# A change to a kernel

A Trainium2 kernel in raw Bass. Each change is traced through the code before it is run; then its result is given, and at the end why.

## The inputs

From the reference program:

~~~python
kernel_name = 'mk_perceiver_d1_seqx_r8_b17c1d'
~~~

The reference program's inputs, by name, type and shape:

~~~text
x: float32 [2, 128, 128]
ctx_1024: float32 [2, 2048, 128]
L0_xattn_Wq: float32 [128, 128]
L0_xattn_bq: float32 [128]
L0_xattn_Wk: float32 [128, 128]
L0_xattn_bk: float32 [128]
L0_xattn_Wv: float32 [128, 128]
L0_xattn_bv: float32 [128]
L0_xattn_Wo: float32 [128, 128]
L0_xattn_bo: float32 [128]
L0_attn_qkv_w: float32 [384, 128]
L0_attn_proj_w: float32 [128, 128]
L0_attn_proj_b: float32 [128]
L0_attn_slopes: float32 [16]
L0_ffn_keys: float32 [16, 128]
L0_ffn_w1: float32 [16, 512, 128]
L0_ffn_b1: float32 [16, 512]
L0_ffn_w2: float32 [16, 128, 512]
L0_ffn_b2: float32 [16, 128]
L0_ffn_rw: float32 [16, 128]
L0_ffn_rb: float32 [16]
~~~

## The kernel

This version passes the check below. Parts that the changes do not touch are left out, as marked.

~~~python
import math
import numpy as np
import concourse.bass as bass
from concourse import mybir
from contextlib import ExitStack
B, S, D, H = 2, 128, 128, 16
DK = D // H
CTX = 2048
E, F, TOP = 16, 512, 4
FC = F // 128
NK = CTX // 128
PAIRS = H // 2
GH = 4
NG = H // GH
HALF = 64
M_ROWS = 3
TERM0 = 16
TERMS = [(0, 0), (0, 1), (0, 2), (1, 0), (1, 1), (2, 0)]
K_RUNS = [(0, 3), (3, 2), (5, 1)]
SCALE = DK ** -0.5
LN_EPS = 1e-5
CLIP = 1e-12
MAX_BIAS = 8.0
ONES2 = 0x3F803F80
def build(nc, x, ctxT, wq, wk, wv, wo, bqk, bv, bo, qkvw, projw, projb, slopes,
          keysT, w1, b1, w2, b2, rwT, rb, ident_in, blocks_in, rot_in, dist_in, tri_in, quart_in, sumrow_in, sel3_in, out):
    fp32, bf16, i32 = mybir.dt.float32, mybir.dt.bfloat16, mybir.dt.int32
    ALU, ACT, AX = mybir.AluOpType, mybir.ActivationFunctionType, mybir.AxisListType
    with ExitStack() as es:
        def sb(name, shape, dt=fp32):
            return es.enter_context(nc.sbuf_tensor(name, shape, dt))
        def sem(name):
            return es.enter_context(nc.semaphore(name))
# ... lines 34 to 37 left out
        rot = sb("rot", [128, 2, DK])
        dist = sb("dist", [128, 128])
        tri = sb("tri", [128, E, E])
        quart = sb("quart", [128, GH])
        sumrow = sb("sumrow", [128, GH])
        xs = sb("xs", [128, B, D])
        cT = sb("cT", [128, B, CTX])
        wqs, wks, wvs, wos = (sb(n, [128, 128]) for n in ("wqs", "wks", "wvs", "wos"))
        qkvs = sb("qkvs", [128, 3 * D])
        projs = sb("projs", [128, D])
        cols = sb("cols", [128, 2])
        bvB, boB, pbB, slB = (sb(n, [128, w]) for n, w in (("bvB", D), ("boB", D), ("pbB", D), ("slB", H)))
        w1s = sb("w1s", [128, E * F])
        b1s = sb("b1s", [128, E * FC])
        b2s = sb("b2s", [E, D])
        keys_s, rw_s = sb("keys_s", [128, E]), sb("rw_s", [128, E])
        rb_s = sb("rb_s", [1, E])
        kst = sb("kst", [128, B, PAIRS, CTX], bf16)
        kf = sb("kf", [128, CTX])
        kr = sb("kr", [128, 2, 1024])
        kmx = sb("kmx", [128, B * H])
        vau = sb("vau", [128, B * NK, H, DK + 1])
        qst = sb("qst", [128, PAIRS, 2, B * S], bf16)
        qf = sb("qf", [128, B * S])
        qr = sb("qr", [128, B * S])
        qp = sb("qp", [128, len(TERMS), B * S], bf16)
        NE = 4
        ex = sb("ex", [128, NE, 512])
        mx2 = sb("mx2", [128, B, H, 2])
        mx = sb("mx", [128, B, H])
        ngm = sb("ngm", [128, GH])
        ngr = sb("ngr", [128, GH])
        mpad = sb("mpad", [128, 2, GH // 2, 128], bf16)
        oS = sb("oS", [128, B, 512])
# ... lines 72 to 74 left out
        mv = sb("mv", [128, B, 2])
        rstd = sb("rstd", [128, B])
        xn = sb("xn", [128, B, D])
        xT = sb("xT", [128, B * S])
        rec = sb("rec", [128, B, H])
        cn = sb("cn", [128, B, D])
# ... lines 81 to 115 left out
        parts_d = nc.dram_tensor("parts_d", [2 * B, 2, 3, DK * PAIRS, 1024], bf16).ap()
        qparts_d = nc.dram_tensor("qparts_d", [2, len(TERMS), DK * PAIRS, B * S], bf16).ap()
        kflat = kst[:].rearrange("p b r k -> p (b r k)").bitcast(fp32)
        w2s = kflat[:, 0:E * FC * D].rearrange("p (n d) -> p n d", d=D)
        sc = [kflat[:, 10240 + 2048 * i:12288 + 2048 * i].rearrange("p (h k) -> p h k", h=H) for i in range(B)]
        pT = [cT[:, b, :].rearrange("p (h k) -> p h k", h=H) for b in range(B)]
        cflat = cT[:].rearrange("p b k -> p (b k)")
        rope = [kflat[:, 8192 + 512 * n:8704 + 512 * n].rearrange("p (b n) -> p b n", b=B) for n in range(3)]
        rankw = [kflat[:, 10240 + 512 * n:10752 + 512 * n].rearrange("p (b e f) -> p b e f", b=B, e=E) for n in range(2)]
        kq = ex[:, 0:B, :].rearrange("p b (h k) -> p b h k", h=GH)
        xsq = qsq
        yT = kflat[:, 12288:12544]
        fe, fC = kr[:, 0, 0:512], kr[:, 0, 512:1024]
        kp = w1s[:, 0:6144].bitcast(bf16).rearrange("p (n t k) -> p n t k", n=2 * B, t=3)
        ksq = ex[:].rearrange("p n k -> p (n k)").bitcast(bf16).rearrange("p (n k) -> p n k", n=2 * NG)
        kfs = [kf[:], w1s[:, 6144:8192]]
        alibi = kf[:].rearrange("p (h k) -> p h k", h=H)
        hid = [cflat[:, 1024 * i:1024 * (i + 1)].rearrange("p (f t) -> p f t", f=FC) for i in range(4)]
        ps = es.enter_context(nc.psum_tensor("ps", [128, 8, 512], fp32))
        d_x, d_w, d_wq, d_wv, d_q, d_wt, d_w2, d_out, d_const, d_bl, d_bv = (sem("d_" + n) for n in (
            "x", "w", "wq", "wv", "q", "wt", "w2", "out", "const", "bl", "bv"))
        d_c = [sem(f"d_c{n}") for n in range(2 * B)]
        d_kb = [sem(f"d_kb{n}") for n in range(2 * B)]
        d_kd = [sem(f"d_kd{n}") for n in range(2 * B)]
        d_qd = sem("d_qd")
        d_fg, d_fc, d_fs = sem("d_fg"), sem("d_fc"), sem("d_fs")
        s = {n: sem("s_" + n) for n in (
            "dve", "pool", "act", "pe", "init", "rstd", "xn", "xT", "xTc", "q", "qf", "qparts", "kproj", "kfe", "kcast", "kr", "kparts",
            "ksq", "kn", "kmx", "v", "vau", "unitA", "redA", "mpad", "mT", "mrow", "scB", "exp", "pv",
            "blk", "kmxT", "ones", "v2", "zb", "va", "selb", "wp3", "w3c", "xe", "nrm", "redn", "lowa", "okc", "tab", "alibi", "qkv", "rope", "qkT", "qkTc", "s2", "sc2", "ex2", "pT", "pTd", "pTa",
            "pv2", "cn2", "gprep", "lgt", "lgs", "rex", "wts", "wTp", "wTc", "up", "gelu", "wb", "mul", "down", "y", "yc", "yt",
            "f_C", "f_Cc", "f_sc", "f_ex", "f_max", "f_pv", "f_add", "f_end", "f_clr",
            "oS", "oT", "bnd", "low", "cnt", "flag", "cn", "cnT", "cnTc", "o", "x1")}
        block = es.enter_context(nc.Block())
        def units():
            return [(8 * g + GH * f + j, g // NG, GH * (g % NG) + j, f)
                    for g in range(B * NG) for f in range(2) for j in range(GH)]
        UNITS = units()
        def turn_bank(g):
            return 7 if g <= NG else 6
        N_CONST = 17
        LEAD = 2
        LAG = 2
# ... lines 159 to 161 left out
        def bad_rows(eng):
            eng.wait_ge(s["flag"], 1)
            return eng.value_load(flag[0:1, 0:1], min_val=0, max_val=128)
# ... lines 165 to 183 left out
        def _(sp):
            sp.dma_start(wks[:], wk).then_inc(d_w, 16)
            sp.dma_start(cT[:, 0, 0:1024], ctxT[0, :, 0:1024]).then_inc(d_c[0], 16)
            sp.dma_start(xs[:], x.rearrange("b s d -> s b d")).then_inc(d_x, 16)
            sp.dma_start(cols[:, 0:2], bqk).then_inc(d_w, 16)
            sp.dma_start(ident[:], ident_in).then_inc(d_x, 16)
            sp.dma_start(wqs[:], wq).then_inc(d_wq, 16)
            sp.dma_start(cT[:, 0, 1024:CTX], ctxT[0, :, 1024:CTX]).then_inc(d_c[1], 16)
            sp.dma_start(cT[:, 1, 0:1024], ctxT[1, :, 0:1024]).then_inc(d_c[2], 16)
            sp.dma_start(wvs[:], wv).then_inc(d_wv, 16)
            sp.dma_start(cT[:, 1, 1024:CTX], ctxT[1, :, 1024:CTX]).then_inc(d_c[3], 16)
            def parts_out(n):
                sp.wait_ge(s["kparts"], n + 1)
                for a in range(2):
                    sp.dma_start(parts_d[n, a].rearrange("t r n -> r t n"), kp[HALF * a:HALF * a + HALF, n]).then_inc(d_kd[n], 16)
            def stack(n):
                b, k0 = n // 2, 1024 * (n % 2)
                sp.wait_ge(s["ones"], n + 1)
                sp.wait_ge(d_kd[n], 32)
                for a in range(2):
                    for t0, m in K_RUNS:
                        r0 = HALF * a + TERM0 + DK * t0
                        sp.dma_start(kst[r0:r0 + DK * m, b, :, k0:k0 + 1024],
                                     parts_d[n, a, 0:m].rearrange("t (d p) n -> (t d) p n", d=DK)).then_inc(d_kb[n], 16)
            sp.wait_ge(s["qparts"], 1)
            for a in range(2):
                sp.dma_start(qparts_d[a].rearrange("t r n -> r t n"), qp[HALF * a:HALF * a + HALF]).then_inc(d_qd, 16)
            parts_out(0)
            sp.wait_ge(s["init"], 1)
            sp.wait_ge(d_qd, 32)
            for a in range(2):
                r0 = HALF * a + TERM0
                sp.dma_start(qst[r0:HALF * a + HALF, :, a, :],
                             qparts_d[a].rearrange("t (d p) n -> (t d) p n", d=DK)).then_inc(d_q, 16)
            for n in range(2 * B):
                if n + 1 < 2 * B:
                    parts_out(n + 1)
                stack(n)
            for n in range(2 * B):
                sp.wait_ge(d_kd[n], 32)
            for n in range(4):
                sp.dma_start(w1s[:, n * E * F // 4:(n + 1) * E * F // 4], w1[:, n * E * F // 4:(n + 1) * E * F // 4])\
                    .then_inc(d_wt, 16)
            clip_moves(sp)
# ... lines 228 to 234 left out
        def _(pool):
            chain = [0]
            def link(ins):
                chain[0] += 1
                ins.then_inc(s["pool"], 1)
                pool.wait_ge(s["pool"], chain[0])
            def rstds(n):
                pool.wait_ge(s["rstd"], 2 * n + 1)
                pool.tensor_tensor(rstd[:], rstd[:], expo[:, 0:B], ALU.pow).then_inc(s["rstd"], 1)
            pool.dma_start(blocks[:], blocks_in).then_inc(d_bl, 16)
            pool.dma_start(bvB[:], bv.broadcast_to([128, D])).then_inc(d_bv, 16)
            def ones(n):
                pool.memset(kst[:, n // 2, :, 1024 * (n % 2):1024 * (n % 2) + 1024].bitcast(i32), ONES2).then_inc(s["ones"], 1)
# ... lines 248 to 255 left out
            link(pool.memset(vau[:, :, :, DK:DK + 1], 1.0))
            pool.sem_inc(s["init"], 1)
            for n in range(B * NK // 4):
                if n == 0:
                    pool.wait_ge(d_bv, 16)
                pool.wait_ge(s["va"], n + 1)
                v4 = vau[:, 4 * n:4 * n + 4, :, 0:DK]
                pool.tensor_tensor(v4, v4, bvB[:].rearrange("p (h d) -> p h d", h=H).unsqueeze(1).broadcast_to([128, 4, H, DK]),
                                   ALU.add).then_inc(s["vau"], 1)
            pool.wait_ge(s["nrm"], 1)
            n32 = nrm[:].rearrange("p b h -> p (b h)")
            pool.tensor_tensor(n32, n32, expo[:, 32:64], ALU.pow).then_inc(s["nrm"], 1)
            for dst, src in ((wos[:], wo), (boB[:], bo.broadcast_to([128, D])), (qkvs[:], qkvw), (projs[:], projw),
                             (pbB[:], projb.broadcast_to([128, D])), (slB[:], slopes.broadcast_to([128, H])),
                             (rot[:], rot_in), (dist[:], dist_in), (tri[:], tri_in), (quart[:], quart_in), (sumrow[:], sumrow_in),
                             (b1s[:], b1), (b2s[:], b2), (keys_s[:], keysT), (rw_s[:], rwT), (rb_s[:], rb), (sel3[:], sel3_in)):
                pool.dma_start(dst, src).then_inc(d_const, 16)
            pool.wait_ge(d_const, 16 * N_CONST)
            link(pool.tensor_scalar(sl8[:], slB[:], MAX_BIAS, None, ALU.mult))
            pool.wait_ge(s["kparts"], 2 * B)
            link(pool.tensor_tensor(alibi, dist[:].unsqueeze(1).broadcast_to([128, H, 128]),
                                    sl8[:].unsqueeze(2).broadcast_to([128, H, 128]), ALU.mult))
            link(pool.memset(neg[:], -1.0))
            link(pool.tensor_scalar(gk[:], keys_s[:], 2.0, None, ALU.mult))
            link(pool.tensor_tensor(gk[:], gk[:], rw_s[:], ALU.add))
            link(pool.tensor_tensor(ksq2[:], keys_s[:], keys_s[:], ALU.mult))
            pool.sem_inc(s["tab"], 1)
            rstds(1)
            rstds(2)
        @block.vector
        def _(dve):
            chain = [0]
            def link(ins):
                chain[0] += 1
                ins.then_inc(s["dve"], 1)
                dve.wait_ge(s["dve"], chain[0])
            def layer_norm(n):
                for b in range(B):
                    last = dve.bn_stats(st[:, b, :], xs[:, b, :])
                link(last)
                for b in range(B):
                    last = dve.bn_aggr(mv[:, b, :], st[:, b, :])
                link(last)
                dve.tensor_scalar(rstd[:], mv[:, :, 1], LN_EPS, None, ALU.add).then_inc(s["rstd"], 1)
                dve.wait_ge(s["rstd"], 2 * n + 2)
                for b in range(B):
                    last = dve.tensor_scalar(xn[:, b, :], xs[:, b, :], mv[:, b, 0:1], rstd[:, b:b + 1],
                                             ALU.subtract, ALU.mult)
                last.then_inc(s["xn"], 1)
                dve.wait_ge(s["xT"], n + 1)
                dve.tensor_copy(xT[:], ps[:, 7, 0:B * S]).then_inc(s["xTc"], 1)
            dve.memset(qst[:].bitcast(i32), 0).then_inc(s["init"], 1)
            dve.wait_ge(d_x, 32)
            link(dve.tensor_copy(identb[:], ident[:]))
            layer_norm(0)
            dve.wait_ge(d_w, 16 * 2)
            dve.wait_ge(s["q"], 1)
            link(dve.tensor_scalar(qf[:], ps[:, 7, 0:B * S], cols[:, 0:1], None, ALU.add))
            link(dve.tensor_copy(qp[:, 0:3, :], qf[:].unsqueeze(1).broadcast_to([128, 3, B * S])))
            link(dve.tensor_tensor(qr[:], qf[:], qp[:, 0, :], ALU.subtract))
            link(dve.tensor_copy(qp[:, 3:5, :], qr[:].unsqueeze(1).broadcast_to([128, 2, B * S])))
            dve.tensor_tensor(qp[:, 5, :], qr[:], qp[:, 3, :], ALU.subtract).then_inc(s["qparts"], 1)
            dve.wait_ge(d_bl, 16)
            dve.tensor_copy(blocksb[:], blocks[:]).then_inc(s["blk"], 1)
            for n in range(2 * B):
                kn = kfs[n // 2][:, 1024 * (n % 2):1024 * (n % 2) + 1024]
                if n >= 2:
                    dve.wait_ge(s["kparts"], n - 1)
                dve.wait_ge(s["kfe"], 2 * (n + 1))
                link(dve.tensor_tensor(kr[:, n % 2], kn, kp[:, n, 0, :], ALU.subtract))
                link(dve.tensor_copy(kp[:, n, 1, :], kr[:, n % 2]))
                dve.tensor_tensor(kp[:, n, 2, :], kr[:, n % 2], kp[:, n, 1, :], ALU.subtract).then_inc(s["kparts"], 1)
            def norms_max():
                dve.wait_ge(s["kn"], 1)
                dve.tensor_reduce(out=kmx[:].rearrange("p (b h) -> p b h", b=B), in_=ps[:, 6, :].rearrange("p (b c h) -> p b h c", b=B, h=H),
                                  axis=AX.X, op=ALU.max).then_inc(s["kmx"], 1)
                dve.wait_ge(s["kmx"], 1)
                dve.memset(ps[:, 6, :], 0.0).then_inc(s["zb"], 1)
                dve.tensor_tensor(qsq[:], qf[:], qf[:], ALU.mult)
                dve.tensor_scalar(blbk[:], blocks[:], cols[:, 1:2], None, ALU.mult)
            def norms_over_all():
                dve.wait_ge(s["kmxT"], 1)
                link(dve.tensor_reduce(out=kmaxc[:], in_=ps[0:B * H, 7, 0:128], axis=AX.X, op=ALU.max))
                dve.tensor_scalar(kbc[:], kmaxc[:].broadcast_to([B * H, 128]), 1.02, None, ALU.mult).then_inc(s["bnd"], 1)
            def bound_terms():
                dve.wait_ge(s["bnd"], 2)
                bnd = [ps[:, 7, 256 + B * H * t:256 + B * H * (t + 1)].rearrange("p (b h) -> p b h", b=B) for t in range(3)]
                link(dve.tensor_copy(sumq[:], bnd[0]))
                link(dve.tensor_copy(qbk[:], bnd[2]))
                dve.tensor_tensor(nrm[:], sumq[:], bnd[1], ALU.mult).then_inc(s["nrm"], 1)
                dve.wait_ge(s["nrm"], 1)
                dve.memset(ps[:, 7, :], 0.0).then_inc(s["zb"], 1)
            def maxima(n):
# ... lines 349 to 353 left out
                if u % 8 == 7:
                    g = u // 8
                    hs = slice(GH * (g % NG), GH * (g % NG) + GH)
                    dve.wait_ge(s["redA"], u + 1)
                    link(dve.tensor_tensor(mx[:, b, hs], mx2[:, b, hs, 0], mx2[:, b, hs, 1], ALU.max))
                    link(dve.tensor_scalar(ngm[:], mx[:, b, hs], -1.0, None, ALU.mult))
                    if g == 0:
                        dve.wait_ge(s["init"], 2)
                    m = mpad[:, g % 2].rearrange("p r (a c) -> p (r a) c", a=2)
                    link(dve.tensor_copy(m[:, :, 0], ngm[:]))
                    link(dve.tensor_tensor(ngr[:], ngm[:], m[:, :, 0], ALU.subtract))
                    link(dve.tensor_copy(m[:, :, 1], ngr[:]))
                    dve.tensor_tensor(m[:, :, 2], ngr[:], m[:, :, 1], ALU.subtract).then_inc(s["mpad"], 1)
            def rows(g):
                b, r = g // NG, 2 * (g % NG)
                dve.wait_ge(s["mT"], g + 1)
                for a in range(2):
                    last = dve.tensor_copy(
                        qst[HALF * a:HALF * a + M_ROWS, r:r + 2, a, b * S:(b + 1) * S],
                        ps[HALF * a:HALF * a + M_ROWS, turn_bank(g), 0:128].bitcast(bf16).rearrange("p (r n) -> p r n", r=2))
                last.then_inc(s["mrow"], 1)
            def normalise(b, bank, before):
                dve.wait_ge(s["oT"], before + b + 1)
                o = ps[:, bank, :].rearrange("p (n g c) -> p n g c", n=NG, g=GH)
                r4 = rec[:, b, :].rearrange("p (n g) -> p n g", n=NG)
                link(dve.reciprocal(r4, o[:, :, :, DK]))
                dve.tensor_tensor(cn[:, b, :].rearrange("p (n g d) -> p n g d", n=NG, g=GH), o[:, :, :, 0:DK],
                                  r4.unsqueeze(3).broadcast_to([128, NG, GH, DK]), ALU.mult).then_inc(s["cn"], 1)
            def sums(b):
                dve.wait_ge(s["pv"], NK * NG * (b + 1))
                dve.tensor_copy(oS[:, b, :], ps[:, 6 + b, :]).then_inc(s["oS"], 1)
# ... lines 385 to 398 left out
            dve.wait_ge(s["nrm"], 2)
            link(dve.tensor_tensor(low[:], qbk[:], nrm[:], ALU.subtract))
            link(dve.tensor_tensor(low[:], low[:], mx[:], ALU.subtract))
            dve.sem_inc(s["lowa"], 1)
            for b in range(B):
# ... lines 404 to 410 left out
            dve.wait_ge(s["cnt"], 2)
            dve.tensor_scalar(flag[:], ps[0:1, 7, 0:1], -1.0, 128.0, ALU.mult, ALU.add).then_inc(s["flag"], 1)
            with dve.If(bad_rows(dve)):
                dve.memset(facc[:], 0.0).then_inc(s["f_clr"], 1)
                with dve.Fori(0, B) as b:
                    with dve.Fori(0, NG) as n:
                        g = b * NG + n
                        dve.wait_ge(s["f_C"], g + 1)
                        dve.tensor_scalar(fC, ps[:, 2, :], CLIP, None, ALU.mult).then_inc(s["f_Cc"], 1)
                        with dve.Fori(0, NK) as c:
                            it = g * NK + c
# ... lines 422 to 426 left out
                            for j in range(GH):
                                q = slice(32 * j, 32 * j + DK + 1)
                                last = dve.tensor_tensor(facc[q, :], facc[q, :], ps[q, 1, 0:128], ALU.add)
                            last.then_inc(s["f_add"], 1)
                            dve.wait_ge(s["f_add"], it + 1)
# ... lines 432 to 439 left out
            dve.wait_ge(d_const, 16 * N_CONST)
            link(dve.tensor_tensor(xs[:], xs[:], boB[:].unsqueeze(1).broadcast_to([128, B, D]), ALU.add))
            link(dve.tensor_tensor(xs[:], xs[:], ps[:, 6, 0:B * D].rearrange("p (b d) -> p b d", b=B), ALU.add))
            layer_norm(1)
            for b in range(B):
# ... lines 445 to 449 left out
                for a in range(2):
                    dve.tensor_tensor(t[:, :, a], qk[:, :, a], cs[:, a].unsqueeze(1).broadcast_to(h2), ALU.mult)
                    last = dve.tensor_tensor(u[:, :, a], qk[:, :, 1 - a], sn[:, a].unsqueeze(1).broadcast_to(h2), ALU.mult)
                link(last)
                dve.tensor_tensor(rope[2][:, b, :], rope[0][:, b, :], rope[1][:, b, :], ALU.add).then_inc(s["rope"], 1)
            for b in range(B):
                dve.wait_ge(s["qkT"], b + 1)
                dve.tensor_copy(qT[:, b, :], ps[:, 6 + b, 0:128])
                dve.tensor_tensor(kq[:, b], ps[:, 6 + b, 128:256].unsqueeze(1).broadcast_to([128, GH, 128]),
                                  quart[:].unsqueeze(2).broadcast_to([128, GH, 128]), ALU.mult).then_inc(s["qkTc"], 1)
            dve.wait_ge(s["tab"], 1)
            def weights_back(u):
                dve.wait_ge(s["pT"], u + 1)
                dve.tensor_copy(pT[u // NG][:, 4 * (u % NG):4 * (u % NG) + 4, :],
                                ps[:, u, :].rearrange("p (h k) -> p h k", h=4)).then_inc(s["pTd"], 1)
            for u in range(B * NG):
                b, hs = u // NG, slice(GH * (u % NG), GH * (u % NG) + GH)
                dve.wait_ge(s["s2"], u + 1)
                link(dve.scalar_tensor_tensor(out=sc[b][:, hs, :].rearrange("p h k -> p (h k)"), in0=ps[:, u, :], scalar=SCALE,
                                              in1=alibi[:, hs, :].rearrange("p h k -> p (h k)"), op0=ALU.mult, op1=ALU.add))
                link(dve.tensor_reduce(out=sm[:, b, hs], in_=sc[b][:, hs, :], axis=AX.X, op=ALU.max))
                dve.tensor_scalar(sm[:, b, hs], sm[:, b, hs], -1.0, None, ALU.mult).then_inc(s["sc2"], 1)
                if u >= 2 and u % 2 == 0:
                    weights_back(u - 2)
# ... lines 474 to 480 left out
            dve.tensor_copy(cnT[:], ps[:, 3, 0:B * S]).then_inc(s["cnTc"], 1)
            link(dve.tensor_tensor(xs[:], xs[:], pbB[:].unsqueeze(1).broadcast_to([128, B, D]), ALU.add))
            dve.wait_ge(s["o"], 2)
            link(dve.tensor_tensor(xs[:], xs[:], ps[:, 2, 0:B * D].rearrange("p (b d) -> p b d", b=B), ALU.add))
            layer_norm(2)
            dve.wait_ge(s["xTc"], 3)
            dve.tensor_tensor(xsq[:], xT[:], xT[:], ALU.mult).then_inc(s["lgs"], 1)
            dve.wait_ge(s["lgt"], 1)
            link(dve.tensor_copy(lg[:], ps[:, 7, 256:256 + B * E].rearrange("p (b e) -> p b e", b=B)))
            link(dve.tensor_reduce(out=lmx[:], in_=lg[:], axis=AX.X, op=ALU.max))
            dve.tensor_tensor(wr[:], lg[:], lmx[:].unsqueeze(2).broadcast_to([128, B, E]), ALU.subtract).then_inc(s["rex"], 1)
            gt, eq = rankw
            for b in range(B):
                f_ = lg[:, b].unsqueeze(1).broadcast_to([128, E, E])
                e_ = lg[:, b].unsqueeze(2).broadcast_to([128, E, E])
                dve.tensor_tensor(gt[:, b], f_, e_, ALU.is_gt)
                last = dve.tensor_tensor(eq[:, b], f_, e_, ALU.is_equal)
# ... lines 498 to 501 left out
            link(dve.tensor_tensor(gt.rearrange("p b e f -> p (b e f)"), gt.rearrange("p b e f -> p (b e f)"),
                                   eq.rearrange("p b e f -> p (b e f)"), ALU.add))
            link(dve.tensor_reduce(out=rk[:], in_=gt, axis=AX.X, op=ALU.add))
            dve.wait_ge(s["rex"], 2)
            link(dve.scalar_tensor_tensor(out=wr[:], in0=rk[:], scalar=TOP - 0.5, in1=wr[:], op0=ALU.is_lt, op1=ALU.mult))
            link(dve.tensor_reduce(out=wsum[:], in_=wr[:], axis=AX.X, op=ALU.add))
            link(dve.reciprocal(wsum[:], wsum[:]))
            link(dve.tensor_tensor(wr[:], wr[:], wsum[:].unsqueeze(2).broadcast_to([128, B, E]), ALU.mult))
            link(dve.tensor_copy(wr3[:, :, 0, :], wr[:]))
            link(dve.tensor_tensor(wrr[:], wr[:], wr3[:, :, 0, :], ALU.subtract))
            link(dve.tensor_copy(wr3[:, :, 1, :], wrr[:]))
            dve.tensor_tensor(wr3[:, :, 2, :], wrr[:], wr3[:, :, 1, :], ALU.subtract).then_inc(s["wts"], 1)
            dve.wait_ge(s["wTp"], 1)
            dve.tensor_copy(w3T[:], ps[0:3 * E, 5, 0:B * S // 2].bitcast(bf16)).then_inc(s["wTc"], 1)
            dve.wait_ge(s["wTp"], 2)
            dve.tensor_copy(wT[:], ps[0:E, 7, 0:B * S]).then_inc(s["wTc"], 1)
            for e in range(E):
                dve.wait_ge(s["gelu"], FC * (e + 1))
                dve.wait_ge(s["wb"], e + 1)
                dve.tensor_tensor(hid[e % 4], hid[e % 4],
                                  ps[:, 4 + e % 2, 0:B * S].unsqueeze(1).broadcast_to([128, FC, B * S]), ALU.mult)\
                    .then_inc(s["mul"], 1)
            dve.wait_ge(s["y"], 1)
            dve.tensor_copy(yT, ps[:, 6, 0:B * S]).then_inc(s["yc"], 1)
            dve.wait_ge(s["yt"], 1)
            dve.tensor_tensor(xs[:], xs[:], ps[:, 7, 0:B * D].rearrange("p (b d) -> p b d", b=B), ALU.add).then_inc(s["x1"], 1)
        @block.scalar
        def _(act):
            act.wait_ge(s["pool"], 1)
            act.activation(zero[:, 0:B], expo[:, 0:B], ACT.Exp)
            act.wait_ge(d_w, 16 * 2)
            def k_piece(u):
                n = u // 2
                h = slice(512 * (u % 2), 512 * (u % 2) + 512)
                act.wait_ge(s["kproj"], u + 1)
                act.activation(kp[:, n, 0, h], ps[:, u % 4, :], ACT.Identity, bias=cols[:, 1:2])
                act.activation(kfs[n // 2][:, 512 * (u % 4):512 * (u % 4) + 512], ps[:, u % 4, :], ACT.Identity,
                               bias=cols[:, 1:2]).then_inc(s["kfe"], 1)
                act.activation(ksq[:, u, :], ps[:, u % 4, :], ACT.Square).then_inc(s["ksq"], 1)
            def v_piece(n):
                act.wait_ge(s["v"], n + 1)
                act.activation(vau[:, 4 * n:4 * n + 4, :, 0:DK], ps[:, 4 + n % 2, :].rearrange("p (c h d) -> p c h d", c=4, h=H),
                               ACT.Copy).then_inc(s["va"], 1)
            for n in range(B * NG + 4):
                if n < B * NG:
                    k_piece(n)
                if n >= 4:
                    v_piece(n - 4)
            for g in range(B * NG):
                for c in range(NK):
                    n = NK * g + c
                    act.wait_ge(s["scB"], n + 1)
                    if n >= NE:
                        act.wait_ge(s["pv"], n - NE + 1)
                    act.activation(ex[:, n % NE, :], ps[:, 4 + n % 2, :], ACT.Exp, scale=SCALE).then_inc(s["exp"], 1)
            act.wait_ge(s["lowa"], 1)
            act.activation(nrm[:], low[:], ACT.Exp, scale=SCALE).then_inc(s["okc"], 1)
            with act.If(bad_rows(act)):
                with act.Fori(0, B * NG * NK) as it:
                    act.wait_ge(s["f_sc"], it + 1)
                    act.activation(fe, ps[:, 0, :], ACT.Exp, scale=SCALE).then_inc(s["f_ex"], 1)
            act.wait_ge(d_const, 16 * N_CONST)
            act.activation(sel3b[:], sel3[:], ACT.Copy).then_inc(s["selb"], 1)
# ... lines 565 to 569 left out
            def weights_back(u):
                act.wait_ge(s["pT"], u + 1)
                act.activation(pT[u // NG][:, 4 * (u % NG):4 * (u % NG) + 4, :], ps[:, u, :].rearrange("p (h k) -> p h k", h=4),
                               ACT.Copy).then_inc(s["pTa"], 1)
            for u in range(B * NG):
                b = u // NG
                act.wait_ge(s["sc2"], u + 1)
                for h in range(GH * (u % NG), GH * (u % NG) + GH):
                    last = act.activation(sc[b][:, h, :], sc[b][:, h, :], ACT.Exp, bias=sm[:, b, h:h + 1])
                last.then_inc(s["ex2"], 1)
                if u >= 2 and u % 2 == 0:
# ... lines 581 to 584 left out
            for e in range(E):
                if e >= 4:
                    act.wait_ge(s["down"], e - 3)
                for n in range(FC):
                    act.wait_ge(s["up"], 2 * e + n // 2 + 1)
                    act.activation(hid[e % 4][:, n, :], ps[:, (2 * e + n // 2) % 4, 256 * (n % 2):256 * (n % 2) + 256], ACT.Gelu,
                                   bias=b1s[:, FC * e + n:FC * e + n + 1]).then_inc(s["gelu"], 1)
        @block.tensor
        def _(pe):
            cTf = cT[:].rearrange("p b k -> p (b k)")
            def norms(u):
                pe.wait_ge(s["ksq"], u + 1)
                if u == 0:
                    pe.wait_ge(s["blk"], 1)
                for c in range(4):
                    c0 = H * (4 * u + c)
                    last = pe.matmul(ps[:, 6, c0:c0 + H], ksq[:, u, 128 * c:128 * c + 128], blocksb[:], start=True, stop=True)
                if u == B * NG - 1:
                    last.then_inc(s["kn"], 1)
            def norms_turned():
                pe.wait_ge(s["kmx"], 1)
                pe.transpose(ps[0:B * H, 7, 0:128], kmx[:], ident[:]).then_inc(s["kmxT"], 1)
            def bound():
                pe.wait_ge(s["bnd"], 1)
                pe.matmul(ps[:, 7, 256 + B * H:256 + 2 * B * H], kbc[:], ident[0:B * H, 0:B * H], start=True, stop=True)
                for b in range(B):
                    c0 = 256 + H * b
                    pe.matmul(ps[:, 7, c0:c0 + H], qsq[:, b * S:(b + 1) * S], blocks[:], start=True, stop=True)
                    c0 += 2 * B * H
                    last = pe.matmul(ps[:, 7, c0:c0 + H], qf[:, b * S:(b + 1) * S], blbk[:], start=True, stop=True)
                last.then_inc(s["bnd"], 1)
            def keys(u):
                pe.wait_ge(d_c[u // 2], 16)
                if u >= 4:
                    pe.wait_ge(s["ksq"], u - 3)
                pe.matmul(ps[:, u % 4, :], wks[:], cTf[:, 512 * u:512 * u + 512], start=True, stop=True)\
                    .then_inc(s["kproj"], 1)
            def vals(n):
                if n >= 2:
                    pe.wait_ge(s["va"], n - 1)
                pe.wait_ge(d_wv, 16)
                for j in range(4):
                    c = 4 * n + j
                    last = pe.matmul(ps[:, 4 + n % 2, 128 * j:128 * j + 128], cTf[:, 128 * c:128 * c + 128], wvs[:],
                                     start=True, stop=True)
                last.then_inc(s["v"], 1)
            pe.wait_ge(d_w, 16 * 2)
            keys(0)
            keys(1)
            pe.wait_ge(s["xn"], 1)
            for b in range(B):
                last = pe.transpose(ps[:, 7, b * S:(b + 1) * S], xn[:, b, :], ident[:])
            last.then_inc(s["xT"], 1)
            keys(2)
            pe.wait_ge(s["xTc"], 1)
            pe.wait_ge(d_wq, 16)
            pe.matmul(ps[:, 7, 0:B * S], wqs[:], xT[:], start=True, stop=True).then_inc(s["q"], 1)
            keys(3)
            for n in range(4):
                vals(n)
                keys(4 + n)
            def unit(n):
                u, b, h, f = UNITS[n]
                if u == 0:
                    pe.wait_ge(d_q, 32)
                    pe.wait_ge(s["ksq"], NG * B)
                if u % 32 in (0, GH):
                    pe.wait_ge(d_kb[2 * b + f], 32 * len(K_RUNS))
                if u >= 2:
                    pe.wait_ge(s["redA"], u - 1)
                for j in range(2):
                    k0 = 1024 * f + 512 * j
                    last = pe.matmul(ps[:, 2 * (u % 2) + j, :], qst[:, h // 2, h % 2, b * S:(b + 1) * S],
                                     kst[:, b, h // 2, k0:k0 + 512], start=True, stop=True)
                last.then_inc(s["unitA"], 1)
            def turn(g):
                pe.wait_ge(s["mpad"], g + 1)
                if g:
                    pe.wait_ge(s["mrow"], g)
                else:
                    pe.wait_ge(s["zb"], 2)
                if g == NG + 1:
                    pe.wait_ge(s["oS"], 1)
                for r in range(2):
                    last = pe.transpose(ps[:, turn_bank(g), 64 * r:64 * r + 64].bitcast(bf16), mpad[:, g % 2, r, :], identb[:])
                last.then_inc(s["mT"], 1)
# ... lines 671 to 697 left out
            def ahead(n):
                if n < len(UNITS):
                    unit(n)
                if n % 8 == 0 and n:
                    turn(n // 8 - 1)
            for nu in range(8 + LEAD):
# ... lines 704 to 711 left out
                if 3 <= nu < 3 + NG:
                    vals(NG + nu - 3)
            nu = 8 + LEAD
            for g in range(B * NG):
# ... lines 716 to 724 left out
            def turn_sums(b):
                for n in range(NG):
                    last = pe.transpose(ps[:, 4 + b, 128 * n:128 * n + 128], oS[:, b, 128 * n:128 * n + 128], ident[:])
                return last
# ... lines 729 to 734 left out
            with pe.If(bad_rows(pe)):
                pe.wait_ge(d_const, 16 * N_CONST)
                pe.sem_inc(s["f_pv"], 1)
                with pe.Fori(0, B * NG) as g:
                    pe.wait_ge(d_fg, (g + 1) * 48)
                    for j in range(GH):
                        last = pe.matmul(ps[:, 2, 128 * j:128 * j + 128], sumrow[:, j:j + 1].broadcast_to([128, 128]), fo[:],
                                         start=True, stop=True)
                    last.then_inc(s["f_C"], 1)
# ... lines 744 to 767 left out
            def turn_norm(n):
                pe.wait_ge(s["xn"], n + 1)
                for b in range(B):
                    last = pe.transpose(ps[:, 7, b * S:(b + 1) * S], xn[:, b, :], ident[:])
                last.then_inc(s["xT"], 1)
                pe.wait_ge(s["xTc"], n + 1)
            turn_norm(1)
            for b in range(B):
                pe.matmul(ps[:, 4 + b, 0:3 * D], xT[:, b * S:(b + 1) * S], qkvs[:], start=True, stop=True).then_inc(s["qkv"], 1)
            for b in range(B):
                pe.wait_ge(s["rope"], b + 1)
# ... lines 779 to 781 left out
            for b in range(B):
                pe.wait_ge(s["qkTc"], B if b else 1)
                for n in range(NG):
                    r = slice(32 * n, 32 * n + 32)
                    if b == 1 and n == 0:
                        pe.wait_ge(s["v2"], B)
# ... lines 788 to 802 left out
            def turn_sums2(b):
                pe.wait_ge(s["oS"], B + b + 1)
                for n in range(NG):
                    last = pe.transpose(ps[:, 4 * b + 1, 128 * n:128 * n + 128], oS[:, b, 128 * n:128 * n + 128], ident[:])
                last.then_inc(s["oT"], 1)
# ... lines 808 to 829 left out
            def up(e):
                if e >= 2:
                    pe.wait_ge(s["gelu"], FC * (e - 1))
                pe.wait_ge(d_wt, 16 * 4)
                for n in range(FC):
                    f0 = F * e + 128 * n
                    last = pe.matmul(ps[:, (2 * e + n // 2) % 4, 256 * (n % 2):256 * (n % 2) + 256], w1s[:, f0:f0 + 128], xT[:],
                                     start=True, stop=True)
                    if n % 2:
                        last.then_inc(s["up"], 1)
            def weights(e):
                if e >= 2:
                    pe.wait_ge(s["mul"], e - 1)
                if e == 1:
                    pe.wait_ge(s["wTc"], 2)
                pe.matmul(ps[:, 4 + e % 2, 0:B * S], sel3b[:, e:e + 1].broadcast_to([3 * E, 128]), w3T[:], start=True, stop=True)\
                    .then_inc(s["wb"], 1)
            def down(e):
                pe.wait_ge(s["mul"], e + 1)
                for n in range(FC):
                    last = pe.matmul(ps[:, 6, 0:B * S], w2s[:, FC * e + n, :], hid[e % 4][:, n, :],
                                     start=(e == 0 and n == 0), stop=False)
                last.then_inc(s["down"], 1)
            up(0)
            pe.wait_ge(s["lgs"], 1)
            for b in range(B):
                o = ps[:, 7, 256 + E * b:256 + E * (b + 1)]
                pe.matmul(o, xsq[:, b * S:(b + 1) * S], neg[:, 0:E], start=True, stop=False)
                pe.matmul(o, neg[:], ksq2[:], start=False, stop=False)
                pe.matmul(o, xT[:, b * S:(b + 1) * S], gk[:], start=False, stop=False)
                last = pe.matmul(o, onec[0:1, :], rb_s[:], start=False, stop=True)
            last.then_inc(s["lgt"], 1)
# ... lines 862 to 884 left out
ROWS = np.arange(D).reshape(PAIRS, 2, DK).transpose(1, 2, 0).reshape(D)
def shape_tables():
    ident = np.eye(128, dtype=np.float32)
    blocks = np.eye(H, dtype=np.float32)[ROWS // DK]
    inv = (np.float32(1.0) / np.float32(10000.0) ** (np.arange(0, DK, 2, dtype=np.float32) / np.float32(DK)))
    freqs = np.arange(S, dtype=np.float32)[:, None] * inv[None, :].astype(np.float32)
    sin, cos = np.sin(freqs), np.cos(freqs)
    rot = np.stack([np.concatenate([cos, cos], 1), np.concatenate([-sin, sin], 1)], 1).astype(np.float32)
    pos = np.arange(S, dtype=np.float32)
    dist = np.minimum(pos[None, :] - pos[:, None], 0).astype(np.float32)
    tri = np.broadcast_to(np.tril(np.ones((E, E), np.float32), -1)[None], (128, E, E)).copy()
    quart = np.tile(np.repeat(np.eye(GH, dtype=np.float32), DK, axis=0), (NG, 1))
    sumrow = np.zeros((128, GH), np.float32)
    sumrow[32 * np.arange(GH) + DK, np.arange(GH)] = 1
    return {"ident": ident, "blocks": blocks, "rot": rot, "dist": dist, "tri": tri, "quart": quart, "sumrow": sumrow, "sel3": np.tile(np.eye(E, dtype=np.float32), (3, 1)),}
def kernel(**inputs):
# ... lines 901 to 906 left out
    arrays = {
        "x": i["x"],
        "ctxT": i["ctx_1024"].transpose(0, 2, 1),
        "wq": i[p + "Wq"][ROWS].T, "wk": i[p + "Wk"][ROWS].T, "wv": i[p + "Wv"].T, "wo": i[p + "Wo"].T,
        "bqk": _np.stack([i[p + "bq"][ROWS], i[p + "bk"][ROWS]], axis=1), "bv": i[p + "bv"][None], "bo": i[p + "bo"][None],
        "qkvw": i["L0_attn_qkv_w"].T, "projw": i["L0_attn_proj_w"].T, "projb": i["L0_attn_proj_b"][None],
        "slopes": i["L0_attn_slopes"][None],
# ... lines 914 to 922 left out
    for name, a in arrays.items():
        feed["in_" + name] = _np.ascontiguousarray(a)
        args.append(nc.dram_tensor("in_" + name, a.shape, _mybir.dt.from_np(a.dtype), kind="ExternalInput").ap())
    args.append(nc.dram_tensor("out_x", (B, S, D), _mybir.dt.float32, kind="ExternalOutput").ap())
# ... lines 927 to 929 left out
~~~

## The check

Each version is built for the chip and then run in the instruction-level simulator with its race detector on. The run must end, and the outputs must be finite and agree with the reference within bounds. A version can fail by a data race, a semaphore race, a deadlock, NaN or inf, wrong values, a read of memory that it has not written, or a refusal by the build. The simulator fills memory that was never written with NaN and refuses most reads of bytes that still belong to an earlier tile. The race detector takes semaphore waits and drains, with what follows from them, as order. Queue order serves between TensorE's matmuls and transposes, except in the row-tile case below; on another engine it does not order a compute instruction's write after an earlier compute instruction's read, whatever the distance. It also counts as data races, when nothing orders them, two engines on one PSUM bank and 32-partition quadrant, reads included; two matmuls from different row tiles of one tiling mode into one bank and quadrant; and two Pool instructions in which different Q7 cores both read or both write the same 16 partitions, the cores being counted from each operand's start partition. A wait on an engine's compute instruction covers its earlier compute instructions. Most reads of SBUF or PSUM bytes last written under another tensor's name are refused, padding included.

## Change 1, to the kernel above

~~~diff
--- before.py
+++ after.py
@@ -53,7 +53,7 @@
         keys_s, rw_s = sb("keys_s", [128, E]), sb("rw_s", [128, E])
         rb_s = sb("rb_s", [1, E])
         kst = sb("kst", [128, B, PAIRS, CTX], bf16)
-        kf = sb("kf", [128, CTX])
+        alibi = sb("alibi", [128, H, 128])
         kr = sb("kr", [128, 2, 1024])
         kmx = sb("kmx", [128, B * H])
         vau = sb("vau", [128, B * NK, H, DK + 1])
@@ -128,8 +128,6 @@
         fe, fC = kr[:, 0, 0:512], kr[:, 0, 512:1024]
         kp = w1s[:, 0:6144].bitcast(bf16).rearrange("p (n t k) -> p n t k", n=2 * B, t=3)
         ksq = ex[:].rearrange("p n k -> p (n k)").bitcast(bf16).rearrange("p (n k) -> p n k", n=2 * NG)
-        kfs = [kf[:], w1s[:, 6144:8192]]
-        alibi = kf[:].rearrange("p (h k) -> p h k", h=H)
         hid = [cflat[:, 1024 * i:1024 * (i + 1)].rearrange("p (f t) -> p f t", f=FC) for i in range(4)]
         ps = es.enter_context(nc.psum_tensor("ps", [128, 8, 512], fp32))
         d_x, d_w, d_wq, d_wv, d_q, d_wt, d_w2, d_out, d_const, d_bl, d_bv = (sem("d_" + n) for n in (
@@ -140,7 +138,7 @@
         d_qd = sem("d_qd")
         d_fg, d_fc, d_fs = sem("d_fg"), sem("d_fc"), sem("d_fs")
         s = {n: sem("s_" + n) for n in (
-            "dve", "pool", "act", "pe", "init", "rstd", "xn", "xT", "xTc", "q", "qf", "qparts", "kproj", "kfe", "kcast", "kr", "kparts",
+            "dve", "pool", "act", "pe", "init", "rstd", "xn", "xT", "xTc", "q", "qf", "qparts", "kproj", "k0", "kcast", "kr", "kparts",
             "ksq", "kn", "kmx", "v", "vau", "unitA", "redA", "mpad", "mT", "mrow", "scB", "exp", "pv",
             "blk", "kmxT", "ones", "v2", "zb", "va", "selb", "wp3", "w3c", "xe", "nrm", "redn", "lowa", "okc", "tab", "alibi", "qkv", "rope", "qkT", "qkTc", "s2", "sc2", "ex2", "pT", "pTd", "pTa",
             "pv2", "cn2", "gprep", "lgt", "lgs", "rex", "wts", "wTp", "wTc", "up", "gelu", "wb", "mul", "down", "y", "yc", "yt",
@@ -205,10 +203,10 @@
                         r0 = HALF * a + TERM0 + DK * t0
                         sp.dma_start(kst[r0:r0 + DK * m, b, :, k0:k0 + 1024],
                                      parts_d[n, a, 0:m].rearrange("t (d p) n -> (t d) p n", d=DK)).then_inc(d_kb[n], 16)
+            parts_out(0)
             sp.wait_ge(s["qparts"], 1)
             for a in range(2):
                 sp.dma_start(qparts_d[a].rearrange("t r n -> r t n"), qp[HALF * a:HALF * a + HALF]).then_inc(d_qd, 16)
-            parts_out(0)
             sp.wait_ge(s["init"], 1)
             sp.wait_ge(d_qd, 32)
             for a in range(2):
@@ -272,8 +270,7 @@
                 pool.dma_start(dst, src).then_inc(d_const, 16)
             pool.wait_ge(d_const, 16 * N_CONST)
             link(pool.tensor_scalar(sl8[:], slB[:], MAX_BIAS, None, ALU.mult))
-            pool.wait_ge(s["kparts"], 2 * B)
-            link(pool.tensor_tensor(alibi, dist[:].unsqueeze(1).broadcast_to([128, H, 128]),
+            link(pool.tensor_tensor(alibi[:], dist[:].unsqueeze(1).broadcast_to([128, H, 128]),
                                     sl8[:].unsqueeze(2).broadcast_to([128, H, 128]), ALU.mult))
             link(pool.memset(neg[:], -1.0))
             link(pool.tensor_scalar(gk[:], keys_s[:], 2.0, None, ALU.mult))
@@ -308,23 +305,28 @@
             dve.wait_ge(d_x, 32)
             link(dve.tensor_copy(identb[:], ident[:]))
             layer_norm(0)
-            dve.wait_ge(d_w, 16 * 2)
-            dve.wait_ge(s["q"], 1)
-            link(dve.tensor_scalar(qf[:], ps[:, 7, 0:B * S], cols[:, 0:1], None, ALU.add))
-            link(dve.tensor_copy(qp[:, 0:3, :], qf[:].unsqueeze(1).broadcast_to([128, 3, B * S])))
+            def k_parts(n):
+                k3 = [kp[:, n, t, :] for t in range(3)]
+                rest = kr[:, n % 2]
+                dve.wait_ge(s["k0"], 2 * (n + 1))
+                if n == 0:
+                    dve.wait_ge(d_w, 16 * 2)
+                if n >= 2:
+                    dve.wait_ge(s["kparts"], n - 1)
+                dve.scalar_tensor_tensor(out=rest, in0=ps[:, 2 * (n % 2):2 * (n % 2) + 2, :].rearrange("p a k -> p (a k)"),
+                                         scalar=cols[:, 1:2], in1=k3[0], op0=ALU.add, op1=ALU.subtract).then_inc(s["kr"], 1)
+                dve.wait_ge(s["kr"], n + 1)
+                link(dve.tensor_copy(k3[1], rest))
+                dve.tensor_tensor(k3[2], rest, k3[1], ALU.subtract).then_inc(s["kparts"], 1)
+            k_parts(0)
+            dve.wait_ge(s["qf"], 2)
             link(dve.tensor_tensor(qr[:], qf[:], qp[:, 0, :], ALU.subtract))
             link(dve.tensor_copy(qp[:, 3:5, :], qr[:].unsqueeze(1).broadcast_to([128, 2, B * S])))
             dve.tensor_tensor(qp[:, 5, :], qr[:], qp[:, 3, :], ALU.subtract).then_inc(s["qparts"], 1)
             dve.wait_ge(d_bl, 16)
             dve.tensor_copy(blocksb[:], blocks[:]).then_inc(s["blk"], 1)
-            for n in range(2 * B):
-                kn = kfs[n // 2][:, 1024 * (n % 2):1024 * (n % 2) + 1024]
-                if n >= 2:
-                    dve.wait_ge(s["kparts"], n - 1)
-                dve.wait_ge(s["kfe"], 2 * (n + 1))
-                link(dve.tensor_tensor(kr[:, n % 2], kn, kp[:, n, 0, :], ALU.subtract))
-                link(dve.tensor_copy(kp[:, n, 1, :], kr[:, n % 2]))
-                dve.tensor_tensor(kp[:, n, 2, :], kr[:, n % 2], kp[:, n, 1, :], ALU.subtract).then_inc(s["kparts"], 1)
+            for n in range(1, 2 * B):
+                k_parts(n)
             def norms_max():
                 dve.wait_ge(s["kn"], 1)
                 dve.tensor_reduce(out=kmx[:].rearrange("p (b h) -> p b h", b=B), in_=ps[:, 6, :].rearrange("p (b c h) -> p b h c", b=B, h=H),
@@ -530,23 +532,41 @@
             act.wait_ge(s["pool"], 1)
             act.activation(zero[:, 0:B], expo[:, 0:B], ACT.Exp)
             act.wait_ge(d_w, 16 * 2)
-            def k_piece(u):
-                n = u // 2
-                h = slice(512 * (u % 2), 512 * (u % 2) + 512)
+            def k_first(u):
                 act.wait_ge(s["kproj"], u + 1)
-                act.activation(kp[:, n, 0, h], ps[:, u % 4, :], ACT.Identity, bias=cols[:, 1:2])
-                act.activation(kfs[n // 2][:, 512 * (u % 4):512 * (u % 4) + 512], ps[:, u % 4, :], ACT.Identity,
-                               bias=cols[:, 1:2]).then_inc(s["kfe"], 1)
+                act.activation(kp[:, u // 2, 0, 512 * (u % 2):512 * (u % 2) + 512], ps[:, u % 4, :], ACT.Identity,
+                               bias=cols[:, 1:2]).then_inc(s["k0"], 1)
+            def k_square(u):
+                act.wait_ge(s["kr"], u // 2 + 1)
                 act.activation(ksq[:, u, :], ps[:, u % 4, :], ACT.Square).then_inc(s["ksq"], 1)
             def v_piece(n):
                 act.wait_ge(s["v"], n + 1)
                 act.activation(vau[:, 4 * n:4 * n + 4, :, 0:DK], ps[:, 4 + n % 2, :].rearrange("p (c h d) -> p c h d", c=4, h=H),
                                ACT.Copy).then_inc(s["va"], 1)
-            for n in range(B * NG + 4):
-                if n < B * NG:
-                    k_piece(n)
-                if n >= 4:
-                    v_piece(n - 4)
+            k_first(0)
+            k_first(1)
+            k_first(2)
+            act.wait_ge(s["q"], 1)
+            act.activation(qf[:], ps[:, 7, 0:B * S], ACT.Identity, bias=cols[:, 0:1]).then_inc(s["qf"], 1)
+            act.activation(qp[:, 0:3, :], ps[:, 7, 0:B * S].unsqueeze(1).broadcast_to([128, 3, B * S]), ACT.Identity,
+                           bias=cols[:, 0:1]).then_inc(s["qf"], 1)
+            k_first(3)
+            k_square(0)
+            k_square(1)
+            v_piece(0)
+            k_first(4)
+            k_first(5)
+            k_square(2)
+            k_square(3)
+            v_piece(1)
+            k_first(6)
+            k_first(7)
+            v_piece(2)
+            v_piece(3)
+            for u in range(4, 8):
+                k_square(u)
+            for n in range(4, B * NG):
+                v_piece(n)
             for g in range(B * NG):
                 for c in range(NK):
                     n = NK * g + c
@@ -617,6 +637,7 @@
                 pe.wait_ge(d_c[u // 2], 16)
                 if u >= 4:
                     pe.wait_ge(s["ksq"], u - 3)
+                    pe.wait_ge(s["kr"], u // 2 - 1)
                 pe.matmul(ps[:, u % 4, :], wks[:], cTf[:, 512 * u:512 * u + 512], start=True, stop=True)\
                     .then_inc(s["kproj"], 1)
             def vals(n):
@@ -640,14 +661,20 @@
             pe.wait_ge(d_wq, 16)
             pe.matmul(ps[:, 7, 0:B * S], wqs[:], xT[:], start=True, stop=True).then_inc(s["q"], 1)
             keys(3)
-            for n in range(4):
-                vals(n)
-                keys(4 + n)
+            vals(0)
+            keys(4)
+            keys(5)
+            vals(1)
+            keys(6)
+            keys(7)
+            vals(2)
+            vals(3)
             def unit(n):
                 u, b, h, f = UNITS[n]
                 if u == 0:
                     pe.wait_ge(d_q, 32)
                     pe.wait_ge(s["ksq"], NG * B)
+                    pe.wait_ge(s["kr"], 2 * B)
                 if u % 32 in (0, GH):
                     pe.wait_ge(d_kb[2 * b + f], 32 * len(K_RUNS))
                 if u >= 2:
~~~

### Trace

1. The diff by hunk.
 - `kf` becomes a tensor `alibi` [128, H, 128]. The views `kfs` and `alibi` go.
 - Semaphore `kfe` becomes `k0`. SP puts `parts_out(0)` before the `qparts` wait.
 - Pool drops its wait on `kparts` before writing `alibi`.
 - DVE gets `k_parts(n)`, which reads PSUM banks 0,1 or 2,3 directly and increments `kr`. It now takes `qf` and `qp[0:3]` from ACT.
 - ACT splits `k_piece` into `k_first` (`k0`) and `k_square` (`ksq`), adds two `qf` activations from bank 7, and gets a hand-written order.
 - PE adds a `kr` wait in `keys` and `unit`, and groups keys(4),(5) and keys(6),(7).

2. Space and names. `kf` held 2048 fp32 per partition and `alibi` holds 16*128 = 2048 fp32, so there is no growth. DVE uses `alibi[:, hs, :]`, which works on the tensor as on the old view. Pool writes all of it before `tab` is raised, and DVE has `dve.wait_ge(s["tab"], 1)` before its first read. The semaphore count is unchanged. No printed line still names `kf`, `kfs` or `kfe`. Whether the unprinted parts of attend, clip_moves, maxima, scores or values do cannot be told.

3. Does the removed Pool wait guard something else? The instructions after it write `alibi`, `neg`, `gk` and `ksq2`, and then `rstd`. The wait held back the aliasing of `alibi` on `kf`, and that aliasing is gone. `gk` is linked between its two writes. Loading `w1s` over `kp` is still guarded on SP by `sp.wait_ge(d_kd[n], 32)` for all four n, and those DMAs start only after `kparts`.

4. Is DVE's PSUM read ordered after the matmuls and after ACT's read of the same banks? For n=0 it waits `k0` >= 2. ACT raises `k0` on k_first(0) and k_first(1), each behind `kproj` >= u+1. n=1 waits 4, n=2 waits 6 and n=3 waits 8. ACT issues k_first in order 0..7, so each count means exactly the right pieces, and the PE writes follow transitively.

5. Which ACT reads can meet DVE on one bank and quadrant?
 - While k_parts(0) reads banks 0,1, ACT does k_first(2) on bank 2, the bank 7 reads and k_first(3) on bank 3. k_square(0) waits `kr` >= 1.
 - While k_parts(1) reads 2,3, ACT may do squares 0,1 (banks 0,1), v_piece(0) (bank 4) and k_first(4),(5) (banks 0,1). k_square(2) waits `kr` >= 2.
 - While k_parts(2) reads 0,1, ACT has k_square(2),(3) and k_first(6),(7) on banks 2,3, plus v pieces on 4,5. k_square(4) waits `kr` >= 3.
 - While k_parts(3) reads 2,3, ACT squares 4,5 use 0,1. k_square(6) waits `kr` >= 4.
 No pair shares a bank.

6. PE against those readers. keys(4) waits `ksq` >= 1 and `kr` >= 4//2-1 = 1. keys(5) waits 2 and 1. keys(6) waits 3 and 2. keys(7) waits 4 and 2. Squares run in order 0..7, so `ksq` >= u-3 means k_square(u-4) is done, which covers the earlier k_first(u-4). Banks 0,1 are thus free of DVE at keys(4), and banks 2,3 at keys(6). unit 0 overwrites banks 0 and 1 after `ksq` >= 8 and `kr` >= 4, which finishes every reader of banks 0 to 3.

7. Bank 7. DVE copies xT out and raises `xTc`, PE waits for that before the q matmul, and ACT waits `q` >= 1. The next printed PE write there is `norms_turned`, behind `kmx`, itself behind `kn` after the last square on ACT, which comes later than both `qf` activations. DVE no longer reads q there. Closed by `pe.wait_ge(s["kmx"], 1)`.

8. Operands. `scalar_tensor_tensor` has one PSUM tensor input, one bf16 SBUF input and a [128,1] scalar. The Trainium skill's PSUM page allows at most one tensor input from PSUM and does not count pointer scalars. Banks 2(n%2) and +1 are adjacent, so the flattening to 1024 is contiguous, and the advanced-details page states that one instruction may read several PSUM banks. The output is fp32 in SBUF. ACT's `qp[:, 0:3, :]` output [128,3,256] matches its broadcast input; a source step of 0 writes nothing twice.

9. Values. The rest is (ps + bias) - bf16(ps + bias), the same difference as through the old fp32 copy. `qp[0:3]` rounds the same fp32 sum that `qf` holds. The later parts are unchanged, so accuracy stays.

10. SBUF hazards on DVE. `kr[:, 0]` is rewritten at n=2 behind `kparts` >= 1, which ends k_parts(0)'s final read; n=3 waits 2. The write of `rest` is followed by `dve.wait_ge(s["kr"], n + 1)` and the copy to part 1 is linked. `qr` reads `qf` and `qp[0]` after `qf` >= 2. Later `qsq` and PE's `bound` read `qf` behind that same DVE point. SP reads `qp` after `qparts`, which covers the ACT write through DVE. `cols` is ready behind `d_w` >= 32, the full sum of two DMAs, on both ACT and DVE.

11. Could the new orders close a cycle?
 - DVE finishes layer_norm(0) with PE's transposes, which need only keys(0),(1), whose banks are fresh. k_parts(0) needs k_first(0),(1), with no dependence on q.
 - ACT then needs keys(2), and q after `xTc`, both issued. k_first(3) follows keys(3). k_square(0) has `kr` = 1.
 - keys(4),(5) need squares 0 and 1. v_piece(0) needs vals(0), issued before keys(4).
 - k_square(2) needs k_parts(1), which needs `k0` = 4 and the q parts, all earlier. v_piece(1) needs vals(1), after keys(5), whose waits are met.
 - keys(6),(7) need `ksq` 3 and 4 and `kr` 2, all met before ACT's k_first(6). vals(2),(3) need `va` 1 and 2.
 - `k_parts(2)` and (3) need `k0` 6 and 8 and `kparts` 1 and 2, so the last squares run. v_piece(4..7) come after them, and of ACT's counts PE's unit 0 waits only for those squares. No cycle closes.

12. SP order. `parts_out(0)` waits `kparts` >= 1, which DVE raises before `qparts`, and neither depends on a later SP transfer. k_parts(0) uses only loads already started. `stack` still waits `ones` and `d_kd[n]`.

13. Semaphore counts. `kr` and `kparts` are raised by DVE alone, and `k0`, `qf` and `ksq` by ACT alone, in queue order. `ksq` ends at 8, `kr` at 4 and `k0` at 8, matching the last waits. No other printed line raises or waits on `kr` or `qf`.

14. Weighing. The riskiest new access is DVE's direct read of banks 0 to 3 beside ACT and PE. It is closed by `act.wait_ge(s["kr"], u // 2 + 1)` and `pe.wait_ge(s["kr"], u // 2 - 1)`, with the unit wait at 2*B. No printed line leaves a fault, so the forecast is a pass; the residue is unprinted use of a removed name.

Verdict before the run: it passes the check (chance of passing: 90 in 100).

### Result

The version passed the check.

## Why change 1 passed

A near version failed with a data race:

~~~text
PsumBankConflict: PSUM bank conflict (core 0): DVE READ(ps) and the earlier Activation READ(ps) both use PSUM bank 0, partitions 0-31, and nothing orders them: the earlier instruction is Activation instruction #4 and engine DVE is only synchronized with Activation instructions through #3.
Prior Instruction I-965 : ACT Activation out=[dt.bfloat16@ex_set:[[4096, 128], [1, 512]]] in=[dt.float32@ps_set:[[4096, 128], [1, 512]], 0, 1, 0] func=ActivationFunctionType.Square  update:S[s_ksq]++1
[cut]
~~~

From that version to this one:

~~~diff
--- before.py
+++ after.py
@@ -538,4 +538,5 @@
                                bias=cols[:, 1:2]).then_inc(s["k0"], 1)
             def k_square(u):
+                act.wait_ge(s["kr"], u // 2 + 1)
                 act.activation(ksq[:, u, :], ps[:, u % 4, :], ACT.Square).then_inc(s["ksq"], 1)
             def v_piece(n):
@@ -543,10 +544,6 @@
                 act.activation(vau[:, 4 * n:4 * n + 4, :, 0:DK], ps[:, 4 + n % 2, :].rearrange("p (c h d) -> p c h d", c=4, h=H),
                                ACT.Copy).then_inc(s["va"], 1)
-            def k_pieces(n):
-                for u in (2 * n, 2 * n + 1):
-                    k_first(u)
-                for u in (2 * n, 2 * n + 1):
-                    k_square(u)
-            k_pieces(0)
+            k_first(0)
+            k_first(1)
             k_first(2)
             act.wait_ge(s["q"], 1)
@@ -555,12 +552,19 @@
                            bias=cols[:, 0:1]).then_inc(s["qf"], 1)
             k_first(3)
+            k_square(0)
+            k_square(1)
+            v_piece(0)
+            k_first(4)
+            k_first(5)
             k_square(2)
             k_square(3)
-            v_piece(0)
-            k_pieces(2)
             v_piece(1)
+            k_first(6)
+            k_first(7)
             v_piece(2)
-            k_pieces(3)
-            for n in range(3, B * NG):
+            v_piece(3)
+            for u in range(4, 8):
+                k_square(u)
+            for n in range(4, B * NG):
                 v_piece(n)
             for g in range(B * NG):
@@ -662,7 +666,7 @@
             keys(5)
             vals(1)
-            vals(2)
             keys(6)
             keys(7)
+            vals(2)
             vals(3)
             def unit(n):
~~~

The riskiest point is the new DVE read `in0=ps[:, 2 * (n % 2):2 * (n % 2) + 2, :]`, which takes the banks that ACT also squares. `dve.wait_ge(s["k0"], 2 * (n + 1))` orders it only after the `k_first` pair. The squares are kept behind it by `act.wait_ge(s["kr"], u // 2 + 1)`.

The near version lacked that line, and its `k_pieces(0)` issued the square of piece 0 directly after `k_first(0)` and `k_first(1)`. Counting the ACT activations (the `Exp`, two `k_first`, then the square) gives #4 for the square. DVE was synchronized only through #3, as `k0` >= 2 provides. The message names that `Square` on bank 0 and a DVE read; that the read is `k_parts(0)` is likely, since the DVE instruction is cut.

The rule comes from the check and the message: two engines on one bank and quadrant, reads included, need an order. The Trainium skill's PSUM page says the same for ScalarE and VectorE reads.

PE's overwrites are closed by `pe.wait_ge(s["kr"], u // 2 - 1)` with the `ksq` wait, and before unit 0 by `pe.wait_ge(s["kr"], 2 * B)`.

The trace in hindsight. The forecast was right. Step 5 decided it by listing ACT's banks beside each `k_parts`, and step 6 did the same for PE. Recounted: `keys(4)` to `keys(7)` wait `ksq` 1, 2, 3, 4 and `kr` 1, 1, 2, 2. The final counts are `ksq` 8, `kr` 4 and `k0` 8. Step 2 left open whether unprinted lines use a removed name, and the pass settles that. The pass also settles, for the simulator, step 11's claim that no cycle closes and step 9's claim on accuracy. Chip behaviour was not run.

To carry over. When a second engine starts reading a PSUM bank directly in place of an SBUF copy, check every other engine's reads of that bank as well as its writes, and find the wait that orders each pair.
